# A change to a kernel

A Trainium2 kernel in raw Bass. Each change is traced through the code before it is run; then its result is given, and at the end why.

## The inputs

From the reference program:

~~~python
kernel_name = 'mk_seq_preln_d1_jaxref_r8_6dc7f8'
~~~

The reference program's inputs, by name, type and shape:

~~~text
L0_attn_x: float32 [32, 256, 128]
L0_attn_conv_w: float32 [3, 128]
L0_attn_W_bc: float32 [128, 32]
L0_attn_b_bc: float32 [32]
L0_attn_W_dt: float32 [128, 8]
L0_attn_b_dt: float32 [8]
L0_attn_W_dtp: float32 [8, 128]
L0_attn_b_dtp: float32 [128]
L0_attn_A_log: float32 [128, 16]
L0_attn_Dcoeff: float32 [128]
L0_ffn_ln1_g: float32 [128]
L0_ffn_ln1_b: float32 [128]
L0_ffn_w1: float32 [512, 128]
L0_ffn_b1: float32 [512]
L0_ffn_ln2_g: float32 [512]
L0_ffn_ln2_b: float32 [512]
L0_ffn_w2: float32 [128, 512]
L0_ffn_b2: float32 [128]
~~~

## The kernel

This version passes the check below. Parts that the changes do not touch are left out, as marked.

~~~python
from contextlib import ExitStack
import concourse.bass as bass
import concourse.mybir as mybir
F32 = mybir.dt.float32
BF16 = mybir.dt.bfloat16
ALU = mybir.AluOpType
ACT = mybir.ActivationFunctionType
AX = mybir.AxisListType
P = 128
SEQ = 256
NSTATE = 16
DSUB = P // NSTATE
CHUNK = 512
NB = CHUNK // SEQ
TT = CHUNK // P
QUAD = 4
BLOCKS = P // DSUB
PAIRS = BLOCKS // 2
ROUNDS_I = BLOCKS // QUAD
# ... lines 20 to 28 stand in the diff
for _name, _n in (("conv", 3), ("bB", 1), ("bC", 1), ("bdtp", 1), ("D", 1), ("g1", 1), ("lb1", 1),
                  ("b1", HC), ("g2", HC), ("lb2", HC), ("Alog", BLOCKS),
                  ("wB", P), ("wC", P), ("w1T", HID), ("w2T", HID)):
# ... lines 32 to 42 stand in the diff
        self.base, self.i = base, i
    def __add__(self, n):
        return Item(self.base + n, self.i)
    def times(self, per, plus):
        v = per * self.base + plus
        return v if self.i is None else self.i * (2 * per) + v
# ... lines 49 to 51 left out
def wait(eng, sem, value):
    if isinstance(value, int) and value <= 0:
        return
    eng.wait_ge(sem, value)
def preln_ssm_ffn(nc, x, cols, dt_rows, b2_row, out, n_chunks):
    ctx = ExitStack()
    def sb(name, shape, dt=F32):
        return ctx.enter_context(nc.sbuf_tensor(name, shape, dt))
    def pb(name):
        return ctx.enter_context(nc.psum_tensor(name, [P, CHUNK], F32))
    def sem(name):
        return ctx.enter_context(nc.semaphore(name))
    with ctx:
        consts = sb("consts", [P, NCOLS])
        dtw = sb("dtw", [8, 2 * P + 1])
        b2r = sb("b2r", [1, P])
        ident = sb("ident", [P, P])
# ... lines 69 to 75 stand in the diff
        diag_conv = sb("diag_conv", [P, 3, P])
        diag_D = sb("diag_D", [P, P])
        neg_a = sb("neg_a", [P, BLOCKS])
        w_pre = sb("w_pre", [P, P])
        b_pre = sb("b_pre", [P, 1])
# ... lines 81 to 84 left out
        w1g = sb("w1g", [P, HID])
# ... lines 86 to 89 left out
        const_row = sb("const_row", [P, P])
        def col(name):
            a, n = COLS[name]
            return consts[:, a:a + n]
        xf = sb("xf", [P, 2, TT, P])
        xb = sb("xb", [P, 2, TT, P])
# ... lines 96 to 99 left out
        zT = sb("zT", [P, 2, NB, SEQ + 2])
        u = sb("u", [P, CHUNK])
        B_rep = sb("B_rep", [P, 2, CHUNK])
        C_rep = sb("C_rep", [P, 2, CHUNK])
        relu_pre = sb("relu_pre", [P, CHUNK])
        abs_pre = sb("abs_pre", [P, CHUNK])
        exp_pre = sb("exp_pre", [P, CHUNK])
        ln_pre = sb("ln_pre", [P, CHUNK])
        drive_in = sb("drive_in", [P, 2, CHUNK])
# ... lines 109 to 115 stand in the diff
        stats_b = sb("stats_b", [P, TT, 6])
        mom_b = sb("mom_b", [P, 7, TT])
        rstd_b = sb("rstd_b", [P, TT])
        zz = sb("zz", [P, TT, P])
        zzT = sb("zzT", [P, CHUNK])
        x2c = sb("x2c", [P, TT, P])
        hid = sb("hid", [P, HC, CHUNK])
# ... lines 123 to 135 stand in the diff
        s_pe = sem("pe_setup")
        s_act = sem("act_setup")
        s_xf = [sem("xf_loaded0"), sem("xf_loaded1")]
# ... lines 139 to 142 left out
        s_ztps, s_zt, s_conv, s_u = sem("zT_psum"), sem("zT_ready"), sem("conv_psum"), sem("u_ready")
        s_preps, s_bps, s_cps = sem("pre_psum"), sem("B_psum"), sem("C_psum")
        s_abs, s_exp, s_ln = sem("abs_ready"), sem("exp_ready"), sem("ln_ready")
        s_b, s_c = sem("B_ready"), sem("C_ready")
        s_dt, s_dtx = sem("dt_ready"), sem("dtx_ready")
        s_hi, s_mid, s_rest, s_lo = sem("hi_ready"), sem("mid_ready"), sem("rest_ready"), sem("lo_ready")
        s_dps, s_ips = sem("dt_spread"), sem("dtx_spread")
        s_decay, s_driven, s_state = sem("decay_ready"), sem("driven_ready"), sem("state_ready")
        s_gated, s_sum, s_skip = sem("gated_ready"), sem("quad_summed"), sem("skip_term")
        s_y, s_ytps, s_x2 = sem("y_ready"), sem("yT_psum"), sem("x2_ready")
        s_bstat, s_brstd, s_zz = sem("back_stats"), sem("back_rstd"), sem("zz_ready")
        s_zztps, s_zzt = sem("zzT_psum"), sem("zzT_ready")
        s_h1, s_gelu, s_sq = sem("hidden_psum"), sem("gelu_ready"), sem("square_ready")
        s_x2c, s_h2, s_h2c = sem("x2_const_ready"), sem("ffnT_psum"), sem("ffnT_ready")
        s_sums, s_sumsc, s_means, s_otps = sem("sums_psum"), sem("sums_ready"), sem("means_psum"), sem("ffn_psum")
        s_tstat, s_trstd, s_res = sem("tail_stats"), sem("tail_rstd"), sem("result_ready")
# ... lines 159 to 161 left out
        def chunk(view, item):
            if item.i is None:
                return view[item.base]
# ... lines 165 to 181 stand in the diff
        def _(sp):
            for q in (0, 1):
                sp.sem_inc(s_out[q], 16)
            def load_front(h):
                q = h.base % 2
                wait(sp, s_z, h.times(1, -1))
                sp.dma_start(xf[:, q], chunk(x_v, h)).then_inc(s_xf[q], 16)
            sp.dma_start(consts[:, :], cols).then_inc(s_consts, 16)
            sp.dma_start(dtw[:, :], dt_rows).then_inc(s_consts, 16)
# ... lines 191 to 198 stand in the diff
                    wait(sp, s_zz, h.times(1, -1))
                    sp.dma_start(xb[:, q], chunk(x_v, h)).then_inc(s_xb[q], 16)
                if live(s, COEF):
                    h = s + 1
                    qh = h.base % 2
                    wait(sp, s_ips, h.times(BLOCKS, -BLOCKS))
                    for part, ready in enumerate((s_hi, s_mid, s_lo)):
                        wait(sp, ready, h.times(1, 1))
                        for j in range(QUAD):
                            sp.dma_start(stacked[32 * part:32 * part + 32, qh, j],
                                         parts[32 * j:32 * j + 32, part]).then_inc(s_stack[qh], 16)
# ... lines 210 to 217 left out
        def _(pool):
# ... lines 219 to 238 left out
            for n in range(NSTATE):
                for i in range(ROUNDS_I):
                    a = 32 * i + DSUB * i
                    w = flat[:, a:a + DSUB]
                    last = g.affine_select(out=w, in_=w, compare_op=ALU.not_equal, fill=1.0,
                                           base=-DSUB * n, pattern=[[-1, DSUB]], channel_multiplier=1)
                last.then_inc(s_pool, 1)
# ... lines 246 to 252 stand in the diff
                    g.tensor_tensor(rstd_f[:, :], mom_f[:, 6], minus_half[:, :], ALU.pow).then_inc(s_frstd, 1)
                def rstd_back():
                    wait(pool, s_bstat, h_b.times(5, 5))
                    wait(pool, s_zz, h_b.times(1, 0))
                    g.tensor_tensor(rstd_b[:, :], mom_b[:, 6], minus_half[:, :], ALU.pow).then_inc(s_brstd, 1)
# ... lines 258 to 268 stand in the diff
                    if live(s, SCAN):
                        wait(pool, s_state, s.times(BLOCKS, 2 * pair + 2))
                        if pair % 2 == 0:
                            wait(pool, s_sum, s.times(ROUNDS_I, pair // 2 + 1 - 4))
                        if pair == 0:
                            wait(pool, s_c, s.times(1, 1))
                        g.tensor_tensor(
                            gated[:, pair // 2, 2 * (pair % 2):2 * (pair % 2) + 2, :],
# ... lines 277 to 302 stand in the diff
            a.activation(neg_a[:, :], col("Alog"), ACT.Exp).then_inc(s_act, 1)
            act.wait_ge(s_act, 1)
            a.activation(neg_a[:, :], neg_a[:, :], ACT.Copy, scale=-1.0).then_inc(s_act, 1)
            act.wait_ge(s_act, 2)
            def step(s):
                q = s.base % 2
                h_f, h_c, h_b, h_t = s + FRONT, s + COEF, s + BACK, s + TAIL
# ... lines 310 to 322 stand in the diff
                def pre_ln():
                    wait(act, s_exp, h_c.times(1, 1))
                    a.activation(ln_pre[:, :], exp_pre[:, :], ACT.Ln, bias=1.0).then_inc(s_ln, 1)
# ... lines 326 to 336 stand in the diff
                        wait(act, s_stack[1 - qc], (h_c + -1).halves(16 * 12, 16 * 12))
                    a.copy(parts[:, 0], drive_in[:, :, :]).then_inc(s_hi, 1)
                def mid_part():
                    wait(act, s_rest, h_c.times(1, 1))
                    a.copy(parts[:, 1], rest[:, :, :]).then_inc(s_mid, 1)
                def copy_y():
                    wait(act, s_sum, h_b.times(ROUNDS_I, ROUNDS_I))
                    wait(act, s_ytps, h_b.times(1, 0))
                    a.copy(y_sb[:, :], y_ps[:, :]).then_inc(s_y, 1)
                def copy_zT():
                    wait(act, s_ztps, h_f.times(1, 1))
                    wait(act, s_skip, h_f.times(1, -1))
                    wait(act, s_dtx, h_f.times(1, -1))
# ... lines 350 to 367 stand in the diff
                    a.activation(hid_sq[:, 2 * n:2 * n + 2], hid[:, 2 * n:2 * n + 2],
                                 ACT.Square).then_inc(s_sq, 1)
                def copy_ffnT():
                    wait(act, s_h2, h_t.times(1, 1))
                    wait(act, s_otps, h_t.times(1, 0))
                    a.copy(ffnT[:, :], side[1][:, :]).then_inc(s_h2c, 1)
# ... lines 374 to 416 stand in the diff
            steps(act, rest_of_setup, step)
        @block.vector
        def _(dve):
            v = nc.vector
            done = [0]
            def link(ins):
# ... lines 423 to 430 stand in the diff
            for n in range(3):
                link(v.tensor_scalar(diag_conv[:, n], ident[:, :], col("conv")[:, n:n + 1], None, ALU.mult))
            link(v.tensor_scalar(diag_D[:, :], ident[:, :], col("D"), None, ALU.mult))
# ... lines 434 to 443 stand in the diff
                link(v.scalar_tensor_tensor(wtmp[:, :, :], w_raw, -1.0, w_raw, ALU.mult, ALU.max))
                link(v.reduce_sum(wsum[:, :], wtmp[:, :, :], AX.X))
                dve.wait_ge(s_pe, 2)
# ... lines 447 to 453 stand in the diff
                link(v.tensor_scalar(wq[:, :, :], wtmp[:, :, :], -1.0, RINT, ALU.max, ALU.add))
                link(v.tensor_scalar(wtmp[:, :, :], wq[:, :, :], RINT, None, ALU.subtract))
                for m in range(2):
                    last = v.scalar_tensor_tensor(wq[:, m], wtmp[:, m], wscale[:, m:m + 1], w_raw[:, m],
# ... lines 458 to 461 left out
                for c in range(HC):
                    v.tensor_scalar(w2g[:, c], wq[:, 1, c * P:(c + 1) * P], col("g2")[:, c:c + 1], None, ALU.mult)
                    last = v.tensor_scalar(lb2m[:, c], ones[:, :], col("lb2")[:, c:c + 1], None, ALU.mult)
# ... lines 465 to 468 left out
                for c in range(HC):
                    last = v.tensor_tensor(w2c[:, c], w2g[:, c], y_ps[:, P:2 * P], ALU.subtract)
                link(last)
# ... lines 472 to 492 stand in the diff
                    v.tensor_tensor(m[:, 1], stats[:, :, 1], stats[:, :, 4], ALU.subtract)
                    v.tensor_tensor(m[:, 2], stats[:, :, 2], stats[:, :, 5], ALU.add).then_inc(done, 1)
                    wait(dve, done, h.times(per, 2))
                    v.tensor_scalar(m[:, 4], m[:, 0], 0.5, None, ALU.mult)
                    v.scalar_tensor_tensor(m[:, 3], m[:, 1], 0.25, m[:, 1], ALU.mult, ALU.mult).then_inc(done, 1)
                    wait(dve, done, h.times(per, 3))
                    v.scalar_tensor_tensor(m[:, 5], m[:, 2], 1.0 / P, m[:, 3], ALU.mult, ALU.add).then_inc(done, 1)
                    wait(dve, done, h.times(per, 4))
                    v.tensor_scalar(m[:, 6], m[:, 5], scale, plus, ALU.mult, ALU.add).then_inc(done, 1)
                def norm_stats():
                    wait(dve, s_xf[qn], h_n.halves(16, 16))
                    for n in range(TT):
                        last = v.bn_stats(stats_f[:, n], xf[:, qn, n])
                    last.then_inc(s_fstat, 1)
                    moments(stats_f, mom_f, s_fstat, h_n, 1.0, EPS)
                def norm_z():
                    wait(dve, s_frstd, h_n.times(1, 1))
                    wait(dve, s_ztps, h_n.times(1, 0))
                    for n in range(TT):
                        last = v.tensor_scalar(z[:, n], xf[:, qn, n], mom_f[:, 4, n:n + 1], rstd_f[:, n:n + 1],
                                               ALU.subtract, ALU.mult)
# ... lines 514 to 531 stand in the diff
                        last = v.bn_stats(stats_b[:, n], xb[:, qb, n])
                    last.then_inc(s_bstat, 1)
                    moments(stats_b, mom_b, s_bstat, h_b, 1.0 + EPS, EPS * EPS)
                def back_zz():
                    wait(dve, s_brstd, h_b.times(1, 1))
                    wait(dve, s_zztps, h_b.times(1, 0))
                    for n in range(TT):
                        last = v.tensor_scalar(zz[:, n], xb[:, qb, n], mom_b[:, 4, n:n + 1], rstd_b[:, n:n + 1],
# ... lines 540 to 561 stand in the diff
                    drive_block(s, 0)
                for k in range(BLOCKS):
                    if live(s, SCAN):
                        if k < BLOCKS - 1:
                            drive_block(s, k + 1)
# ... lines 567 to 586 stand in the diff
            mm = nc.tensor.matmul
            pe.wait_ge(s_consts, 48)
            mm(y_ps[:, 0:P], dtw[:, 0:P], dtw[:, P:2 * P], start=True, stop=True)
            mm(y_ps[:, P:P + 1], dtw[:, P:2 * P], dtw[:, 2 * P:2 * P + 1], start=True, stop=True).then_inc(s_pe, 1)
            pe.wait_ge(s_pool, 2 + PARTS + NSTATE)
            pe.wait_ge(s_dve, SETUP_FIRST)
            def rest_of_setup():
                pe.wait_ge(s_dve, SETUP_FIRST + 2)
                mm(y_ps[:, 0:2], ones[:, :], wsum[:, :], start=True, stop=True).then_inc(s_pe, 1)
                pe.wait_ge(s_dve, SETUP_DVE - 3)
# ... lines 597 to 602 left out
                mm(y_ps[:, 2 * P:3 * P], ones[0:1, :], b2r[:, :], start=False, stop=True).then_inc(s_pe, 1)
                pe.wait_ge(s_dve, SETUP_DVE)
            def step(s):
                q = s.base % 2
                h_f, h_c, h_b, h_t = s + FRONT, s + COEF, s + BACK, s + TAIL
                qf = h_f.base % 2
                def spread_block(k):
# ... lines 610 to 621 stand in the diff
                    for j in range(QUAD):
                        last = mm(y_ps[32 * j:32 * j + 32, :], gather[:, i], gated[:, i, j],
                                  start=False, stop=(i == ROUNDS_I - 1), skip_group_check=True)
                    last.then_inc(s_sum, 1)
                def skip_term():
# ... lines 627 to 757 stand in the diff
    import concourse.bacc as bacc
    from concourse.bass_utils import run_bass_kernel_spmd
# ... lines 760 to 790 left out
~~~

## The check

Each version is built for the chip and then run in the instruction-level simulator with its race detector on. The run must end, and the outputs must be finite and agree with the reference within bounds. A version can fail by a data race, a semaphore race, a deadlock, NaN or inf, wrong values, a read of memory that it has not written, or a refusal by the build. The simulator fills memory that was never written with NaN and refuses most reads of bytes that still belong to an earlier tile. The race detector takes semaphore waits and drains, with what follows from them, as order. Queue order serves between TensorE's matmuls and transposes, except in the row-tile case below; on another engine it does not order a compute instruction's write after an earlier compute instruction's read, whatever the distance. It also counts as data races, when nothing orders them, two engines on one PSUM bank and 32-partition quadrant, reads included; two matmuls from different row tiles of one tiling mode into one bank and quadrant; and two Pool instructions in which different Q7 cores both read or both write the same 16 partitions, the cores being counted from each operand's start partition. A wait on an engine's compute instruction covers its earlier compute instructions. Most reads of SBUF or PSUM bytes last written under another tensor's name are refused, padding included.

## Change 1, to the kernel above

~~~diff
--- before.py
+++ after.py
@@ -20,9 +20,10 @@
 HID = 512
 HC = HID // P
 PARTS = 3
-DECAY_BANKS = 3
+DRIVE_BANKS = 3
+DECAYS = 4
 EPS = 1e-5
-SETUP_FIRST, SETUP_DVE = 9, 24
+SETUP_FIRST, SETUP_DVE = 7, 22
 RINT = 1.5 * 2.0 ** 23
 COLS = {}
 _at = 0
@@ -32,11 +33,11 @@
     COLS[_name] = (_at, _n)
     _at += _n
 NCOLS = _at
-def decay_bank(k):
-    return k % DECAY_BANKS if k < BLOCKS - 1 else 1
-def decay_before(k):
+def drive_bank(k):
+    return k % DRIVE_BANKS if k < BLOCKS - 1 else 1
+def drive_before(k):
     for back in range(1, BLOCKS + 1):
-        if decay_bank((k - back) % BLOCKS) == decay_bank(k):
+        if drive_bank((k - back) % BLOCKS) == drive_bank(k):
             return back
 class Item:
     def __init__(self, base, i=None):
@@ -69,7 +70,6 @@
         ones = sb("ones", [P, P])
         avg = sb("avg", [P, P])
         pick_sum = sb("pick_sum", [P, 2, 32])
-        pick_row = sb("pick_row", [P, 2])
         minus_half = sb("minus_half", [P, TT])
         spread = sb("spread", [P, ROUNDS_I, P], BF16)
         gather = sb("gather", [P, ROUNDS_I, 32])
@@ -109,7 +109,7 @@
         rest = sb("rest", [P, 2, CHUNK])
         parts = sb("parts", [P, PARTS, 2, CHUNK], BF16)
         stacked = sb("stacked", [P, 2, QUAD, 2, CHUNK], BF16)
-        driven = sb("driven", [P, 4, CHUNK])
+        decay = sb("decay", [P, DECAYS, CHUNK])
         state = sb("state", [P, 4, 2, CHUNK])
         gated = sb("gated", [P, 4, QUAD, CHUNK])
         y_sb = sb("y_sb", [P, CHUNK])
@@ -123,13 +123,13 @@
         hid_sq = sb("hid_sq", [P, HC, CHUNK])
         ffnT = sb("ffnT", [P, CHUNK])
         sums = sb("sums", [P, CHUNK])
-        mom_t = sb("mom_t", [P, 4, TT])
+        mom_t = sb("mom_t", [P, 5, TT])
         rstd_t = sb("rstd_t", [P, TT])
         ob = sb("ob", [P, 2, TT, P])
-        decay = [pb(f"decay{n}") for n in range(DECAY_BANKS)]
-        inflow = [pb(f"inflow{n}") for n in range(2)]
+        dt_ps = pb("dt_ps")
+        driven = [pb(f"driven{n}") for n in range(DRIVE_BANKS)]
         y_ps = pb("y_ps")
-        side = [pb("side0"), pb("side1")]
+        side = [pb("side0"), pb("side1"), pb("side2")]
         s_consts = sem("consts_loaded")
         s_pool = sem("pool_setup")
         s_dve = sem("dve_setup")
@@ -165,17 +165,17 @@
             return view[bass.ds(item.times(1, 0), 1)].rearrange("c p n d -> p (c n) d")
         def live(s, stage):
             return s.i is not None or 0 <= s.base + stage <= LAST
-        NORM, FRONT, COEF, SCAN, BACK, TAIL = 3, 2, 1, 0, -1, -2
+        FRONT, COEF, SCAN, BACK, TAIL = 2, 1, 0, -1, -2
         def steps(eng, setup_rest, step):
-            for s in (-3, -2, -1):
+            for s in (-2, -1):
                 step(Item(s))
             setup_rest()
             for s in (0, 1):
                 step(Item(s))
-            with eng.Fori(0, (n_chunks - 6) // 2) as i:
+            with eng.Fori(0, (n_chunks - 4) // 2) as i:
                 for par in (0, 1):
                     step(Item(2 + par, i))
-            for s in range(n_chunks - 4, n_chunks + 2):
+            for s in range(n_chunks - 2, n_chunks + 2):
                 step(Item(s))
         block = ctx.enter_context(nc.Block())
         @block.sync
@@ -191,8 +191,8 @@
             sp.dma_start(b2r[:, :], b2_row).then_inc(s_consts, 16)
             def step(s):
                 q = s.base % 2
-                if live(s, NORM):
-                    load_front(s + NORM)
+                if live(s, FRONT):
+                    load_front(s + FRONT)
                 if live(s, SCAN):
                     h = s
                     wait(sp, s_x2c, h.times(1, -1))
@@ -246,7 +246,7 @@
                 pool.wait_ge(s_pool, 3 + PARTS + n)
             def step(s):
                 q = s.base % 2
-                h_n, h_c, h_b, h_t = s + NORM, s + COEF, s + BACK, s + TAIL
+                h_n, h_c, h_b, h_t = s + FRONT, s + COEF, s + BACK, s + TAIL
                 def rstd_norm():
                     wait(pool, s_fstat, h_n.times(5, 5))
                     wait(pool, s_z, h_n.times(1, 0))
@@ -258,11 +258,9 @@
                 def rstd_tail():
                     wait(pool, s_tstat, h_t.times(4, 4))
                     wait(pool, s_res, h_t.times(1, 0))
-                    g.tensor_tensor(rstd_t[:, :], mom_t[:, 3], minus_half[:, :], ALU.pow).then_inc(s_trstd, 1)
-                def residue():
-                    wait(pool, s_hi, h_c.times(1, 1))
-                    g.tensor_tensor(rest[:, :, :], drive_in[:, :, :], parts[:, 0], ALU.subtract).then_inc(s_rest, 1)
+                    g.tensor_tensor(rstd_t[:, :], mom_t[:, 4], minus_half[:, :], ALU.pow).then_inc(s_trstd, 1)
                 def low_part():
+                    wait(pool, s_rest, h_c.times(1, 1))
                     wait(pool, s_mid, h_c.times(1, 1))
                     g.tensor_tensor(parts[:, 2], rest[:, :, :], parts[:, 1], ALU.subtract).then_inc(s_lo, 1)
                 for pair in range(PAIRS):
@@ -277,26 +275,25 @@
                             state[:, pair % 4, :, :],
                             C_rep[:, q, :].unsqueeze(1).broadcast_to([P, 2, CHUNK]),
                             ALU.mult).then_inc(s_gated, 1)
-                    if pair == 3 and live(s, COEF):
-                        residue()
+                    if pair == 0 and live(s, TAIL):
+                        wait(pool, s_res, h_t.times(1, 0))
+                        wait(pool, s_x2, h_t.times(1, 1))
+                        g.tensor_tensor(x2c[:, :, :], xb[:, q],
+                                        const_row[:, :].unsqueeze(1).broadcast_to([P, TT, P]),
+                                        ALU.add).then_inc(s_x2c, 1)
+                    if pair == 1 and live(s, FRONT):
+                        rstd_norm()
                     if pair == 3 and live(s, BACK):
                         rstd_back()
                     if pair == 4 and live(s, COEF):
                         low_part()
-                    if pair == 5 and live(s, TAIL):
+                    if pair == 6 and live(s, TAIL):
                         rstd_tail()
-                    if pair == 6 and live(s, NORM):
-                        rstd_norm()
-                    if pair == 7 and live(s, BACK):
-                        wait(pool, s_res, h_b.times(1, 0))
-                        wait(pool, s_x2, h_b.times(1, 1))
-                        g.tensor_tensor(x2c[:, :, :], xb[:, h_b.base % 2],
-                                        const_row[:, :].unsqueeze(1).broadcast_to([P, TT, P]),
-                                        ALU.add).then_inc(s_x2c, 1)
             steps(pool, lambda: pool.wait_ge(s_dve, SETUP_DVE), step)
         @block.scalar
         def _(act):
             a = nc.scalar
+            HIDDEN_BANK = (1, 2, 0, 1)
             EXP_LN = "natural_log_exp_and_others"
             act.preload_act_table_set(EXP_LN)
             act.wait_ge(s_consts, 48)
@@ -310,13 +307,15 @@
                 qf, qc = h_f.base % 2, h_c.base % 2
                 def exp_block(k):
                     wait(act, s_dps, s.times(BLOCKS, k + 1))
-                    v = decay[decay_bank(k)][:, :].rearrange("p (b t) -> p b t", b=NB)[:, :, 1:]
-                    a.activation(v, v, ACT.Exp, scale=neg_a[:, k:k + 1]).then_inc(s_decay, 1)
+                    wait(act, s_state, s.times(BLOCKS, k + 1 - DECAYS))
+                    starts = lambda v: v.rearrange("p (b t) -> p b t", b=NB)[:, :, 1:]
+                    a.activation(starts(decay[:, k % DECAYS]), starts(dt_ps[:, :]), ACT.Exp,
+                                 scale=neg_a[:, k:k + 1]).then_inc(s_decay, 1)
                 def pre_parts():
                     wait(act, s_preps, h_c.times(1, 1))
                     wait(act, s_dt, h_c.times(1, 0))
-                    a.activation(relu_pre[:, :], side[0][:, :], ACT.Relu, bias=b_pre[:, 0:1])
-                    a.activation(abs_pre[:, :], side[0][:, :], ACT.Abs, bias=b_pre[:, 0:1]).then_inc(s_abs, 1)
+                    a.activation(relu_pre[:, :], side[2][:, :], ACT.Relu, bias=b_pre[:, 0:1])
+                    a.activation(abs_pre[:, :], side[2][:, :], ACT.Abs, bias=b_pre[:, 0:1]).then_inc(s_abs, 1)
                 def pre_exp():
                     wait(act, s_abs, h_c.times(1, 1))
                     a.activation(exp_pre[:, :], abs_pre[:, :], ACT.Exp, scale=-1.0).then_inc(s_exp, 1)
@@ -326,11 +325,11 @@
                 def copy_B():
                     wait(act, s_bps, h_c.times(1, 1))
                     wait(act, s_driven, h_c.times(BLOCKS, -BLOCKS))
-                    a.activation(B_rep[:, qc], side[1][:, :], ACT.Identity, bias=col("bB")).then_inc(s_b, 1)
+                    a.activation(B_rep[:, qc], side[0][:, :], ACT.Identity, bias=col("bB")).then_inc(s_b, 1)
                 def copy_C():
                     wait(act, s_cps, h_c.times(1, 1))
                     wait(act, s_gated, h_c.times(PAIRS, -PAIRS))
-                    a.activation(C_rep[:, qc], side[0][:, :], ACT.Identity, bias=col("bC")).then_inc(s_c, 1)
+                    a.activation(C_rep[:, qc], side[1][:, :], ACT.Identity, bias=col("bC")).then_inc(s_c, 1)
                 def hi_part():
                     wait(act, s_dtx, h_c.times(1, 1))
                     if h_c.i is not None or h_c.base > 0:
@@ -350,18 +349,18 @@
                     a.copy(zT[:, qf, :, 1:SEQ + 1],
                            side[0][:, :].rearrange("p (b t) -> p b t", b=NB)).then_inc(s_zt, 1)
                 def copy_zzT():
-                    wait(act, s_zztps, h_b.times(1, 1))
-                    wait(act, s_h1, h_b.times(HC, 0))
+                    wait(act, s_zztps, h_t.times(1, 1))
+                    wait(act, s_h1, h_t.times(HC, 0))
                     a.copy(zzT[:, :], side[1][:, :]).then_inc(s_zzt, 1)
                 def silu():
-                    wait(act, s_conv, h_f.times(1, 1))
-                    wait(act, s_cps, h_f.times(1, 0))
+                    wait(act, s_conv, h_c.times(1, 1))
+                    wait(act, s_cps, h_c.times(1, 0))
                     a.activation(u[:, :], side[0][:, :], ACT.Silu).then_inc(s_u, 1)
                 def gelu(c):
-                    wait(act, s_h1, h_b.times(HC, c + 1))
+                    wait(act, s_h1, h_t.times(HC, c + 1))
                     if c == 0:
-                        wait(act, s_sums, h_b.times(1, 0))
-                    a.activation(hid[:, c], side[(c + 1) % 2][:, :], ACT.Gelu,
+                        wait(act, s_sums, h_t.times(1, 0))
+                    a.activation(hid[:, c], side[HIDDEN_BANK[c]][:, :], ACT.Gelu,
                                  bias=bias1[:, c:c + 1]).then_inc(s_gelu, 1)
                 def square(n):
                     wait(act, s_gelu, h_t.times(HC, 2 * n + 2))
@@ -374,43 +373,43 @@
                 def copy_sums():
                     wait(act, s_sums, h_t.times(1, 1))
                     wait(act, s_means, h_t.times(1, 0))
-                    a.copy(sums[:, :], side[1][:, :]).then_inc(s_sumsc, 1)
+                    a.copy(sums[:, :], side[0][:, :]).then_inc(s_sumsc, 1)
                 for k in range(BLOCKS):
                     if live(s, SCAN):
                         exp_block(k)
-                    if live(s, TAIL) and k in (1, 2):
-                        square(k - 1)
+                    if k == 0 and live(s, TAIL):
+                        copy_zzT()
+                    if k == 2:
+                        if live(s, COEF):
+                            silu()
+                        if live(s, TAIL):
+                            for c in range(HC):
+                                gelu(c)
+                        act.preload_act_table_set(EXP_LN)
+                    if live(s, TAIL):
+                        if k in (4, 5):
+                            square(k - 4)
+                        if k == 8:
+                            copy_ffnT()
+                        if k == 10:
+                            copy_sums()
+                    if k == 5 and live(s, BACK):
+                        copy_y()
                     if live(s, COEF):
-                        if k == 3:
+                        if k == 6:
                             pre_parts()
-                        if k == 4:
+                        if k == 7:
                             pre_exp()
                             copy_B()
-                        if k == 5:
+                        if k == 8:
                             pre_ln()
+                        if k == 9:
+                            hi_part()
+                        if k == 11:
                             copy_C()
-                        if k == 7:
-                            hi_part()
-                        if k == 10:
                             mid_part()
-                    if k == 5 and live(s, BACK):
-                        copy_y()
-                    if k == 7 and live(s, TAIL):
-                        copy_ffnT()
-                    if k == 9 and live(s, TAIL):
-                        copy_sums()
-                    if k == 12 and live(s, FRONT):
+                    if k == 14 and live(s, FRONT):
                         copy_zT()
-                    if k == 15:
-                        if live(s, BACK):
-                            copy_zzT()
-                        if live(s, FRONT):
-                            silu()
-                        if live(s, BACK):
-                            for c in range(HC):
-                                gelu(c)
-                        if live(s, FRONT) or live(s, BACK):
-                            act.preload_act_table_set(EXP_LN)
             def rest_of_setup():
                 act.wait_ge(s_dve, SETUP_DVE)
             act.wait_ge(s_dve, SETUP_FIRST)
@@ -423,8 +422,7 @@
                 done[0] += 1
                 ins.then_inc(s_dve, 1)
                 dve.wait_ge(s_dve, done[0])
-            for n in range(DECAY_BANKS):
-                v.memset(decay[n][:, :], 0.0)
+            v.memset(decay[:, :, :], 0.0)
             link(v.memset(zT[:, :, :, :], 0.0))
             dve.wait_ge(s_consts, 48)
             dve.wait_ge(s_pool, 2)
@@ -434,10 +432,6 @@
             dve.wait_ge(s_pe, 1)
             link(v.tensor_copy(w_pre[:, :], y_ps[:, 0:P]))
             link(v.tensor_tensor(b_pre[:, :], y_ps[:, P:P + 1], col("bdtp"), ALU.add))
-            link(v.reduce_sum(pick_row[:, 1:2],
-                              ident[:, :].rearrange("p (c r) -> p c r", r=32)[:, :, 16:32], AX.XY))
-            link(v.tensor_scalar(pick_row[:, 0:1], pick_row[:, 1:2], -1.0 / (16 * HID), 1.0 / (16 * HID),
-                                 ALU.mult, ALU.add))
             assert done[0] == SETUP_FIRST
             def rest_of_setup():
                 w_raw = consts[:, COLS["w1T"][0]:COLS["w1T"][0] + 2 * HID].rearrange("p (a n) -> p a n", a=2)
@@ -447,7 +441,6 @@
                 link(v.tensor_scalar(wscale[:, 0:2], y_ps[:, 0:2], 1.0 / (HID * P), 1e-5, ALU.mult, ALU.max))
                 link(v.reciprocal(wscale[:, 2:4], wscale[:, 0:2]))
                 link(v.reciprocal(wscale[:, 0:2], wscale[:, 2:4]))
-                v.tensor_scalar(pick_row[:, 1:2], pick_row[:, 1:2], 1.0 / (16 * HID), None, ALU.mult)
                 for m in range(2):
                     last = v.tensor_scalar(wtmp[:, m], w_raw[:, m], wscale[:, 2 + m:3 + m], 1.0, ALU.mult, ALU.min)
                 link(last)
@@ -472,21 +465,21 @@
                 assert done[0] == SETUP_DVE, done
             def step(s):
                 q = s.base % 2
-                h_n, h_c, h_b, h_t = s + NORM, s + COEF, s + BACK, s + TAIL
+                h_n, h_c, h_b, h_t = s + FRONT, s + COEF, s + BACK, s + TAIL
                 qn, qc, qb, qt = (h.base % 2 for h in (h_n, h_c, h_b, h_t))
                 def drive_block(m, k):
                     wait(dve, s_ips, m.times(BLOCKS, k + 1))
                     if k == 0:
                         wait(dve, s_b, m.times(1, 1))
-                    v.tensor_tensor(driven[:, k % 4], inflow[k % 2][:, :], B_rep[:, m.base % 2],
+                    v.tensor_tensor(driven[drive_bank(k)][:, :], driven[drive_bank(k)][:, :], B_rep[:, m.base % 2],
                                     ALU.mult).then_inc(s_driven, 1)
                 def scan_block(k):
                     wait(dve, s_decay, s.times(BLOCKS, k + 1))
                     wait(dve, s_driven, s.times(BLOCKS, k + 1))
                     if k % 2 == 0:
                         wait(dve, s_gated, s.times(PAIRS, k // 2 + 1 - 4))
-                    v.tensor_tensor_scan(state[:, (k // 2) % 4, k % 2], decay[decay_bank(k)][:, :],
-                                         driven[:, k % 4], 0.0, ALU.mult, ALU.add).then_inc(s_state, 1)
+                    v.tensor_tensor_scan(state[:, (k // 2) % 4, k % 2], decay[:, k % DECAYS],
+                                         driven[drive_bank(k)][:, :], 0.0, ALU.mult, ALU.add).then_inc(s_state, 1)
                 def moments(stats, m, done, h, scale, plus, per=5):
                     wait(dve, done, h.times(per, 1))
                     v.tensor_tensor(m[:, 0], stats[:, :, 1], stats[:, :, 4], ALU.add)
@@ -514,18 +507,21 @@
                     last.then_inc(s_z, 1)
                 def dt_parts():
                     wait(dve, s_ln, h_c.times(1, 1))
-                    wait(dve, s_rest, h_c.times(1, 0))
                     wait(dve, s_zt, h_c.times(1, 1))
                     v.tensor_tensor(drive_in[:, 0], relu_pre[:, :], ln_pre[:, :], ALU.add).then_inc(s_dt, 1)
                     wait(dve, s_dt, h_c.times(1, 1))
                     v.tensor_tensor(drive_in[:, 1].rearrange("p (b t) -> p b t", b=NB),
                                     drive_in[:, 0].rearrange("p (b t) -> p b t", b=NB),
                                     zT[:, qc, :, 1:SEQ + 1], ALU.mult).then_inc(s_dtx, 1)
+                def residue():
+                    wait(dve, s_hi, h_c.times(1, 1))
+                    wait(dve, s_lo, h_c.times(1, 0))
+                    v.tensor_tensor(rest[:, :, :], drive_in[:, :, :], parts[:, 0], ALU.subtract).then_inc(s_rest, 1)
                 def back_residual():
                     wait(dve, s_ytps, h_b.times(1, 1))
                     wait(dve, s_xb[qb], h_b.halves(16, 16))
                     v.tensor_tensor(xb[:, qb], xb[:, qb],
-                                    side[0][:, :].rearrange("p (n d) -> p n d", n=TT),
+                                    side[2][:, :].rearrange("p (n d) -> p n d", n=TT),
                                     ALU.add).then_inc(s_x2, 1)
                     wait(dve, s_x2, h_b.times(1, 1))
                     for n in range(TT):
@@ -540,22 +536,24 @@
                                                ALU.subtract, ALU.mult)
                     last.then_inc(s_zz, 1)
                 def tail_stats():
-                    means = side[0][:, 0:2 * TT].rearrange("p (n c) -> p n c", c=2)
+                    groups = side[2][:, :].rearrange("p (n c w r) -> p w n c r", n=TT, c=HC, w=2)[:, :, :, :, 0]
                     wait(dve, s_means, h_t.times(1, 1))
-                    v.tensor_copy(mom_t[:, 0], means[:, :, 0]).then_inc(s_tstat, 1)
+                    v.reduce_sum(mom_t[:, 0:2], groups, AX.X).then_inc(s_tstat, 1)
                     wait(dve, s_tstat, h_t.times(4, 1))
-                    v.tensor_tensor(mom_t[:, 1], mom_t[:, 0], mom_t[:, 0], ALU.mult).then_inc(s_tstat, 1)
+                    v.scalar_tensor_tensor(mom_t[:, 2], mom_t[:, 0], 1.0 / HID ** 2, mom_t[:, 0],
+                                           ALU.mult, ALU.mult).then_inc(s_tstat, 1)
                     wait(dve, s_tstat, h_t.times(4, 2))
-                    v.tensor_tensor(mom_t[:, 2], means[:, :, 1], mom_t[:, 1], ALU.subtract).then_inc(s_tstat, 1)
+                    v.scalar_tensor_tensor(mom_t[:, 3], mom_t[:, 1], 1.0 / HID, mom_t[:, 2],
+                                           ALU.mult, ALU.subtract).then_inc(s_tstat, 1)
                     wait(dve, s_tstat, h_t.times(4, 3))
-                    v.tensor_scalar(mom_t[:, 3], mom_t[:, 2], 0.0, EPS, ALU.max, ALU.add).then_inc(s_tstat, 1)
+                    v.tensor_scalar(mom_t[:, 4], mom_t[:, 3], 0.0, EPS, ALU.max, ALU.add).then_inc(s_tstat, 1)
                 def tail_result():
                     wait(dve, s_x2c, h_t.times(1, 1))
                     wait(dve, s_out[qt], h_t.halves(16, 16))
                     wait(dve, s_otps, h_t.times(1, 1))
                     wait(dve, s_trstd, h_t.times(1, 1))
                     for n in range(TT):
-                        last = v.scalar_tensor_tensor(ob[:, qt, n], side[1][:, n * P:(n + 1) * P],
+                        last = v.scalar_tensor_tensor(ob[:, qt, n], side[2][:, n * P:(n + 1) * P],
                                                       rstd_t[:, n:n + 1], x2c[:, n], ALU.mult, ALU.add)
                     last.then_inc(s_res, 1)
                 if s.i is None and s.base == 0:
@@ -567,20 +565,22 @@
                         scan_block(k)
                     if k == BLOCKS - 1 and live(s, SCAN) and live(s + 1, SCAN):
                         drive_block(s + 1, 0)
-                    if k == 5 and live(s, COEF):
+                    if k == 2 and live(s, FRONT):
+                        norm_stats()
+                    if k == 5 and live(s, FRONT):
+                        norm_z()
+                    if k == 6 and live(s, COEF):
                         dt_parts()
                     if k == 7 and live(s, BACK):
                         back_residual()
-                    if k == 9 and live(s, TAIL):
-                        tail_stats()
+                    if k == 8 and live(s, COEF):
+                        residue()
                     if k == 10 and live(s, BACK):
                         back_zz()
                     if k == 12 and live(s, TAIL):
+                        tail_stats()
+                    if k == 15 and live(s, TAIL):
                         tail_result()
-                    if k == 13 and live(s, NORM):
-                        norm_stats()
-                    if k == 15 and live(s, NORM):
-                        norm_z()
             steps(dve, rest_of_setup, step)
         @block.tensor
         def _(pe):
@@ -610,12 +610,11 @@
                     i, j = k // QUAD, k % QUAD
                     if k == 0:
                         wait(pe, s_stack[q], s.halves(16 * 12, 16 * 12))
-                    wait(pe, s_state, s.times(BLOCKS, k + 1 - decay_before(k)))
-                    mm(decay[decay_bank(k)][:, :].rearrange("p (b t) -> p b t", b=NB)[:, :, 1:],
-                       spread[0:96, i], stacked[0:96, q, j, 0].rearrange("p (b t) -> p b t", b=NB)[:, :, 1:],
+                    wait(pe, s_decay, s.times(BLOCKS, k))
+                    mm(dt_ps[:, :], spread[0:96, i], stacked[0:96, q, j, 0],
                        start=True, stop=True).then_inc(s_dps, 1)
-                    wait(pe, s_driven, s.times(BLOCKS, k + 1 - 2))
-                    mm(inflow[k % 2][:, :], spread[0:96, i], stacked[0:96, q, j, 1],
+                    wait(pe, s_state, s.times(BLOCKS, k + 1 - drive_before(k)))
+                    mm(driven[drive_bank(k)][:, :], spread[0:96, i], stacked[0:96, q, j, 1],
                        start=True, stop=True).then_inc(s_ips, 1)
                 def sum_quad(m, i):
                     wait(pe, s_gated, m.times(PAIRS, 2 * i + 2))
@@ -627,131 +626,139 @@
                     wait(pe, s_y, s.times(1, 0))
                     mm(y_ps[:, :].rearrange("p (b t) -> p b t", b=NB), diag_D[:, :], zT[:, q, :, 1:SEQ + 1],
                        start=True, stop=False, skip_group_check=True).then_inc(s_skip, 1)
+                def convolve():
+                    wait(pe, s_zt, h_c.times(1, 1))
+                    for n in range(3):
+                        last = mm(side[0][:, :].rearrange("p (b t) -> p b t", b=NB), diag_conv[:, n],
+                                  zT[:, h_c.base % 2, :, n:n + SEQ], start=(n == 0), stop=(n == 2))
+                    last.then_inc(s_conv, 1)
+                def first(c):
+                    if c == 0:
+                        wait(pe, s_zzt, h_t.times(1, 1))
+                    elif c == 1:
+                        wait(pe, s_res, h_t.times(1, 0))
+                        wait(pe, s_x2, h_t.times(1, 1))
+                    elif c == 2:
+                        if live(s, COEF):
+                            wait(pe, s_u, h_c.times(1, 1))
+                        wait(pe, s_sumsc, h_t.times(1, 0))
+                    else:
+                        wait(pe, s_gelu, h_t.times(HC, 1))
+                    mm(side[(1, 2, 0, 1)[c]][:, :], w1g[:, c * P:(c + 1) * P], zzT[:, :],
+                       start=True, stop=True).then_inc(s_h1, 1)
                 def pre():
                     wait(pe, s_u, h_c.times(1, 1))
-                    wait(pe, s_gelu, h_c.times(HC, -3 * HC + 4))
-                    mm(side[0][:, :], w_pre[:, :], u[:, :], start=True, stop=True).then_inc(s_preps, 1)
+                    if live(s, TAIL):
+                        wait(pe, s_gelu, h_t.times(HC, 2))
+                    else:
+                        wait(pe, s_x2, h_b.times(1, 0))
+                    mm(side[2][:, :], w_pre[:, :], u[:, :], start=True, stop=True).then_inc(s_preps, 1)
                 def fill_B():
-                    wait(pe, s_gelu, h_c.times(HC, -3 * HC + 3))
-                    mm(side[1][:, :], col("wB"), u[:, :], start=True, stop=True).then_inc(s_bps, 1)
-                def fill_C():
-                    wait(pe, s_abs, h_c.times(1, 1))
-                    mm(side[0][:, :], col("wC"), u[:, :], start=True, stop=True).then_inc(s_cps, 1)
-                def second(half):
-                    if half == 0:
-                        wait(pe, s_gelu, h_t.times(HC, HC))
-                        if live(s, COEF):
-                            wait(pe, s_b, h_c.times(1, 1))
-                    for c in (2 * half, 2 * half + 1):
+                    wait(pe, s_u, h_c.times(1, 1))
+                    if live(s, TAIL):
+                        wait(pe, s_gelu, h_t.times(HC, 3))
+                    mm(side[0][:, :], col("wB"), u[:, :], start=True, stop=True).then_inc(s_bps, 1)
+                def second():
+                    wait(pe, s_gelu, h_t.times(HC, HC))
+                    for c in range(HC):
                         last = mm(side[1][:, :], w2c[:, c], hid[:, c], start=(c == 0), stop=(c == HC - 1))
-                    if half == 1:
-                        last.then_inc(s_h2, 1)
+                    last.then_inc(s_h2, 1)
                 def transpose_y():
                     wait(pe, s_y, h_b.times(1, 1))
                     if live(s, COEF):
-                        wait(pe, s_c, h_c.times(1, 1))
-                    for n in range(TT):
-                        last = nc.tensor.transpose(side[0][:, n * P:(n + 1) * P], y_sb[:, n * P:(n + 1) * P], ident[:, :])
+                        wait(pe, s_abs, h_c.times(1, 1))
+                    elif live(s, TAIL):
+                        wait(pe, s_gelu, h_t.times(HC, 2))
+                    for n in range(TT):
+                        last = nc.tensor.transpose(side[2][:, n * P:(n + 1) * P], y_sb[:, n * P:(n + 1) * P], ident[:, :])
                     last.then_inc(s_ytps, 1)
                 def hidden_sums():
                     wait(pe, s_sq, h_t.times(2, 2))
-                    wait(pe, s_h2c, h_t.times(1, 1))
+                    if live(s, COEF):
+                        wait(pe, s_b, h_c.times(1, 1))
                     for n, src in enumerate((hid, hid_sq)):
                         for c in range(HC):
-                            last = mm(side[1][32 * c:32 * c + 32, :], pick_sum[:, n], src[:, c],
+                            last = mm(side[0][32 * c:32 * c + 32, :], pick_sum[:, n], src[:, c],
                                       start=(n == 0), stop=(n == 1), skip_group_check=True)
                     last.then_inc(s_sums, 1)
-                def hidden_means():
+                def fill_C():
+                    wait(pe, s_u, h_c.times(1, 1))
+                    if live(s, TAIL):
+                        wait(pe, s_h2c, h_t.times(1, 1))
+                    mm(side[1][:, :], col("wC"), u[:, :], start=True, stop=True).then_inc(s_cps, 1)
+                def transpose_sums():
                     wait(pe, s_sumsc, h_t.times(1, 1))
                     if live(s, BACK):
                         wait(pe, s_x2, h_b.times(1, 1))
                     for n in range(TT):
-                        last = mm(side[0][:, 2 * n:2 * n + 2], sums[:, n * P:(n + 1) * P], pick_row[:, :],
-                                  start=True, stop=True)
+                        last = nc.tensor.transpose(side[2][:, n * P:(n + 1) * P], sums[:, n * P:(n + 1) * P], ident[:, :])
                     last.then_inc(s_means, 1)
-                def transpose_ffn():
-                    wait(pe, s_h2c, h_t.times(1, 1))
-                    for n in range(TT):
-                        last = nc.tensor.transpose(side[1][:, n * P:(n + 1) * P], ffnT[:, n * P:(n + 1) * P], ident[:, :])
-                    last.then_inc(s_otps, 1)
                 def transpose_z():
                     wait(pe, s_z, h_f.times(1, 1))
                     if live(s, TAIL):
-                        wait(pe, s_tstat, h_t.times(4, 3))
-                    elif live(s, BACK):
-                        wait(pe, s_x2, h_b.times(1, 1))
+                        wait(pe, s_sumsc, h_t.times(1, 1))
                     elif live(s, COEF):
-                        wait(pe, s_c, h_c.times(1, 1))
+                        wait(pe, s_b, h_c.times(1, 1))
                     for n in range(TT):
                         last = nc.tensor.transpose(side[0][:, n * P:(n + 1) * P], z[:, n], ident[:, :])
                     last.then_inc(s_ztps, 1)
-                def convolve():
-                    wait(pe, s_zt, h_f.times(1, 1))
-                    for n in range(3):
-                        last = mm(side[0][:, :].rearrange("p (b t) -> p b t", b=NB), diag_conv[:, n],
-                                  zT[:, qf, :, n:n + SEQ], start=(n == 0), stop=(n == 2))
-                    last.then_inc(s_conv, 1)
                 def transpose_zz():
                     wait(pe, s_zz, h_b.times(1, 1))
-                    if live(s, TAIL):
-                        wait(pe, s_res, h_t.times(1, 1))
-                    elif live(s, COEF):
-                        wait(pe, s_b, h_c.times(1, 1))
+                    if live(s, COEF):
+                        wait(pe, s_c, h_c.times(1, 1))
+                    elif live(s, TAIL):
+                        wait(pe, s_h2c, h_t.times(1, 1))
                     for n in range(TT):
                         last = nc.tensor.transpose(side[1][:, n * P:(n + 1) * P], zz[:, n], ident[:, :])
                     last.then_inc(s_zztps, 1)
-                def first(h, c):
-                    if c == 0:
-                        wait(pe, s_zzt, h.times(1, 1))
-                    elif c == 1:
-                        if live(h, FRONT - BACK):
-                            wait(pe, s_u, (h + (FRONT - BACK)).times(1, 1))
-                        else:
-                            wait(pe, s_tstat, h.times(4, 0))
-                    else:
-                        wait(pe, s_gelu, h.times(HC, c - 1))
-                    mm(side[(c + 1) % 2][:, :], w1g[:, c * P:(c + 1) * P], zzT[:, :],
-                       start=True, stop=True).then_inc(s_h1, 1)
+                def transpose_ffn():
+                    wait(pe, s_h2c, h_t.times(1, 1))
+                    wait(pe, s_tstat, h_t.times(4, 1))
+                    for n in range(TT):
+                        last = nc.tensor.transpose(side[2][:, n * P:(n + 1) * P], ffnT[:, n * P:(n + 1) * P], ident[:, :])
+                    last.then_inc(s_otps, 1)
                 for k in range(BLOCKS):
                     if live(s, SCAN):
                         spread_block(k)
-                    if k <= 2 and live(s, TAIL):
-                        first(h_t, k + 1)
-                    if live(s, COEF):
+                    if k == 0 and live(s, COEF):
+                        convolve()
+                    if k == 1 and live(s, BACK):
+                        sum_quad(h_b, 2)
+                    if live(s, TAIL):
                         if k == 2:
-                            pre()
+                            first(0)
                         if k == 3:
-                            fill_B()
-                        if k == 4:
-                            fill_C()
-                    if k == 3 and live(s, BACK):
+                            first(1)
+                            first(2)
+                            first(3)
+                    if k == 4 and live(s, BACK):
                         sum_quad(h_b, 3)
-                    if live(s, TAIL) and k in (5, 6):
-                        second(k - 5)
-                    if k == 6 and live(s, BACK):
-                        transpose_y()
+                    if k == 5 and live(s, COEF):
+                        pre()
+                    if k == 6 and live(s, COEF):
+                        fill_B()
+                    if k == 6 and live(s, TAIL):
+                        second()
                     if k == 7 and live(s, SCAN):
                         skip_term()
-                    if k == 8 and live(s, TAIL):
-                        hidden_sums()
+                    if k == 8 and live(s, BACK):
+                        transpose_y()
                     if k == 8 and live(s, SCAN):
                         sum_quad(s, 0)
                     if k == 9 and live(s, TAIL):
-                        hidden_means()
-                    if k == 10 and live(s, TAIL):
-                        transpose_ffn()
-                    if k == 11 and live(s, FRONT):
-                        transpose_z()
+                        hidden_sums()
+                    if k == 10 and live(s, COEF):
+                        fill_C()
+                    if k == 12 and live(s, TAIL):
+                        transpose_sums()
                     if k == 12 and live(s, SCAN):
                         sum_quad(s, 1)
                     if k == 13 and live(s, FRONT):
-                        convolve()
-                    if k == 14 and live(s, BACK):
+                        transpose_z()
+                    if k == 15 and live(s, BACK):
                         transpose_zz()
-                    if k == 15 and live(s, SCAN):
-                        sum_quad(s, 2)
-                    if k == 15 and live(s, BACK):
-                        first(h_b, 0)
+                    if k == 15 and live(s, TAIL):
+                        transpose_ffn()
             steps(pe, rest_of_setup, step)
 def kernel(**inputs):
     import numpy as np
~~~

### Trace

1. The diff in order.
- Constants: DRIVE_BANKS=3, DECAYS=4, SETUP_FIRST 7, SETUP_DVE 22. decay_bank becomes drive_bank.
- SBUF: pick_row goes, driven becomes `decay`, mom_t grows to 5 rows.
- PSUM: dt_ps, driven×3, y_ps, side×3, which is 8 banks.
- NORM goes. steps() starts at -2, loops (n_chunks-4)//2 times and ends with n-2..n+1.
- SP: load_front at FRONT.
- Pool: residue leaves, x2c moves to pair 0 in TAIL, rstd_norm to pair 1, rstd_tail to pair 6.
- ACT: exp goes from dt_ps to decay; side banks and slots move; silu/gelu sit at k=2.
- DVE: driven is multiplied in place; residue is added; tail_stats uses reduce_sum.
- PE: every side[] producer has new waits or slots.

2. Setup counts. Links before the assert: zT memset 1, diag_conv 3, diag_D 1, w_pre and b_pre 2, total 7. The remainder was 24-9=15 and is 22-7=15; the removed pick_row line there had no link. `v.memset(decay[:, :, :], 0.0)` precedes a linked memset on the same queue, and ACT waits SETUP_FIRST. Column 0 of each sequence in decay therefore holds a written 0. Closed.

3. Does dt_ps, a single bank, collide? `wait(pe, s_decay, s.times(BLOCKS, k))` makes block k wait for exp k-1, and exp waits `s_dps` k+1. At k=0 it needs 16s, all earlier exps. exp k reuses decay slot k%4 after s_state k-3, so after scan k-4. Ordered.

4. driven banks: 0,1,2,…, k=12→0, 13→1, 14→2, 15→1. drive_before(15)=2, so s_state≥16s+14: scan 13 done. For k=0 it is 4: 16s-3, the previous block 12 done. For k=1 it is 2: 16s, block 15 done. For k=2 it is 4: 16s-1, block 14 done. The in-place product has one PSUM input (B_rep is SBUF) and fp32 output; the scan also has one. The Trainium skill (PSUM page) allows at most one PSUM tensor input on VectorE, which holds.

5. side[0] in step s. convolve waits s_zt≥h_c+1, covering copy_zT from the previous step. first(2) waits s_u and s_sumsc. fill_B waits gelu count 4h_t+3, so gelu(2) has read. hidden_sums waits s_b; without COEF, s_sq follows the gelus. transpose_z waits s_sumsc, or s_b when TAIL is dead. At s=-2 nothing precedes. Each reader is covered.

6. side[1]: transpose_zz → copy_zzT → first(0) on s_zzt; first(3) on gelu(0); second on all four gelus; fill_C on s_h2c; transpose_zz on s_c, or s_h2c. For s=0 and 1, fill_C without TAIL meets the earlier copy_C: s_u for the newer item comes from a silu later on ACT's queue, and a wait covers earlier instructions.

7. side[2]: first(1) waits s_res≥h_t and s_x2≥h_t+1. pre waits gelu count 4h_t+2. transpose_y waits s_abs, transpose_sums s_x2, transpose_ffn s_tstat≥4h_t+1, the only reader being reduce_sum. At s=0 and 1 pre's `s_x2` wait is void (-1, 0); is pre_parts of the previous item still reading? s_u≥h_c+1 covers it, since silu follows it on ACT. No collision.

8. Removed wait `s_rest` in dt_parts: can the next drive_in write overtake residue's read, both on DVE? s_ln≥h_c+1 comes from pre_ln, after ACT's earlier mid_part, which waited s_rest≥h_c. hi_part is earlier on ACT as well. rest is rewritten after s_lo≥h_c, and low_part had waited s_mid. parts[:,2] is guarded through mid and hi_part's stack wait. Transitively closed.

9. Deadlock over the forward waits. DVE k=6 dt_parts needs pre_ln at ACT k=8: exp 8 needs s_state≥5 and spread 8 needs exp 7, while DVE has already finished scan 6. DVE k=7 needs transpose_y at PE k=8: spread 8 needs scans 0..5, ready; s_y comes from ACT k=5, s_abs from k=6. DVE k=8 residue needs hi at ACT k=9: spread 9 needs s_state≥7, ready. Pool pair 4 low_part waits mid at ACT k=11, meanwhile scans through 15 need at most gated pair 3, already issued. DVE k=12 needs transpose_sums at PE k=12, which needs copy_sums at ACT k=10 and s_x2 from k=7. DVE k=13 reaches spread 14 normally.

10. At DVE k=15 `drive_block(s + 1, 0)` precedes tail_result. PE must first end step s: transpose_zz needs k=10's s_zz and transpose_ffn needs k=12's reduce, both earlier. Stacked data needs low_part only. Then PE's first(1) at k=3 needs s_res, after that drive. No cycle.

11. Pool: x2c in TAIL uses `xb[:, q]`, q=s%2=h_t%2. SP loads xb for item s after s_x2c≥s-1, i.e. after item s-2's x2c in this same step; pair 0 needs scans 0 and 1 of s, whose stacks SP issued in step s-1. back_residual uses it one step later. rstd_norm at pair 1 takes stats from DVE k=2 and serves norm_z at k=5. gated slot reuse needs quads 2 and 3 of s-1, at PE k=1 and k=4. No loop.

12. Prologue DVE: norm_z(0) at s=-2 reads mom_f[:,4], which moments(1) at s=-1 rewrites. The rewrite follows waits on s_fstat of later bn_stats, covering norm_z. zT: copy_zT for item s+2 waits skip≥s+1, and convolve of item s is earlier on PE; s_dtx covers DVE. Ordered.

13. Tail arithmetic. `p (n c w r)` with 4·4·2 gives r=16; index 0 leaves p,w,n,c, summed over c to [P,2,4], matching mom_t[:,0:2]. The old weights 1/(16·HID) over 16 rows per group agree with 16 replicated rows. Mean² is sum²/HID²; the variance, clamp and EPS follow; Pool reads mom_t[:,4] after 4h+4. Increments are still four.

14. Loop bounds: for even n, s=2..n-3, then n-2..n+1; FRONT ≤ n-1 and TAIL ≥ 0 inside the loop. hid is rewritten after s_sums≥h_t, which follows second and the squares. y_ps: skip_term waits s_y≥s, and quads 2 and 3 land at k=1 and 4 before copy_y.

15. Forecast. Every moved bank and cross-engine read has an order. The riskiest access is the drive_in rewrite against DVE's own residue, closed by `wait(dve, s_ln, h_c.times(1, 1))` through mid_part's s_rest wait; next is pre at s=0 and 1, closed by s_u. A few SP and setup lines are not printed; nothing shown points to a failure. A pass is expected.

Verdict before the run: it passes the check (chance of passing: 82 in 100).

### Result

The version passed the check.

## Why change 1 passed

A near version deadlocked:

~~~text
DeadlockException: Deadlock detected!
simulate(): machine quiescent with 13 timeline(s) still parked — deadlock:
  Core 0: ACT waits for PE, PE waits for ACT.
  The program has branches, so an instruction said to be still to come may never run.
  Core 0: ACT is stuck at I-1006 (Activation, kernel.py:363): hidden_psum (Sem150) is 3 and must be >= 4. PE I-2984 (Matmult, kernel.py:648) adds 1 on each pass of its loop, and PE is stuck in that loop at I-2999; 23 more instructions would add to it.
[cut]
~~~

From that version to this one:

~~~diff
--- before.py
+++ after.py
@@ -638,6 +638,5 @@
                     elif c == 1:
                         wait(pe, s_res, h_t.times(1, 0))
-                        if live(s, BACK + 0) and not live(s, TAIL - 1):
-                            wait(pe, s_x2, h_b.times(1, 0))
+                        wait(pe, s_x2, h_t.times(1, 1))
                     elif c == 2:
                         if live(s, COEF):
@@ -652,5 +651,5 @@
                     if live(s, TAIL):
                         wait(pe, s_gelu, h_t.times(HC, 2))
-                    elif live(s, BACK - 1 + 1):
+                    else:
                         wait(pe, s_x2, h_b.times(1, 0))
                     mm(side[2][:, :], w_pre[:, :], u[:, :], start=True, stop=True).then_inc(s_preps, 1)
@@ -732,5 +731,4 @@
                             first(1)
                             first(2)
-                        if k == 4:
                             first(3)
                     if k == 4 and live(s, BACK):
~~~

The tightest place is the four gelus at ACT slot 2. ACT issues `exp_block(2)`, then silu, then `for c in range(HC): gelu(c)`, and only afterwards `exp_block(3)`. gelu(3) waits `s_h1` for first(3), so PE must reach first(3) without needing exp 3.

Here `first(3)` stands in `if k == 3:`, behind `spread_block(3)`. That block's `wait(pe, s_decay, s.times(BLOCKS, k))` asks for 16s+3, which exp 2 supplies before any gelu. first(3)'s own wait is gelu(0), so the chain runs.

The near version had first(3) under `if k == 4:`, behind `spread_block(4)`, whose wait is 16s+4: exp 3, queued on ACT behind gelu(3). That closes a cycle. The message fits: ACT holds with `hidden_psum` at 3 and needing 4, which is gelu(3) of item 0 at s=2, in the loop's first trip. PE I-2999 is likely spread_block(4)'s first matmul, waiting for 36.

The deciding rule comes from the code: a wait needing an instruction queued behind its own waiter never ends.

The other two hunks look inert. `s_zzt` already implies `s_x2`, through zz and the back statistics. pre's `s_x2` value is at most 0 whenever TAIL is dead.

On a chip. No chip run of this version is shown, and a pass in the simulator leaves that open.

The trace in hindsight. The forecast was right, but the deadlock walk in steps 9 and 10 never tests ACT's four gelus at k=2 against PE's first(3) at k=3. That is the link on which the near version stopped, so step 15's "riskiest access" is not the place the near version broke.

Step 10 is false in "Stacked data needs low_part only": SP also waits `s_ips`, `s_hi` and `s_mid`. No cycle follows, since `s_lo` already implies hi and mid, and `s_ips`, for the stacked data of item s+1, asks only for 16s, the blocks of items up to s-1.

Recounted and correct: the setup totals, drive_before values, loop end n-3 and slot waits. The 16 replicated rows in step 13 rest partly on pick_sum's setup, which is not printed; the pass settles that doubt.

To carry over. When work moves between slots of in-order engine queues, check for each wait of a batched group (here four gelus before the next exp) that its producer sits behind no wait on something the group itself delays.
